# A change to a kernel

A Trainium2 kernel in raw Bass. Each change is traced through the code before it is run; then its result is given, and at the end why.

## The inputs

From the reference program:

~~~python
kernel_name = 'mk_dlrm_tower_d1_rec_r8_9862b5'
~~~

The reference program's inputs, by name, type and shape:

~~~text
dense_ctx: float32 [2048, 16]
ids: int32 [2048, 27]
tbl_0: float32 [125000, 128]
tbl_1: float32 [12500, 128]
tbl_2: float32 [12500, 128]
tbl_3: float32 [1250, 128]
tbl_4: float32 [1000, 128]
tbl_5: float32 [1000, 128]
tbl_6: float32 [12500, 128]
tbl_7: float32 [1000, 128]
tbl_8: float32 [12500, 128]
tbl_9: float32 [12500, 128]
tbl_10: float32 [1250, 128]
tbl_11: float32 [1000, 128]
tbl_12: float32 [1250, 128]
tbl_13: float32 [1000, 128]
tbl_14: float32 [1250, 128]
tbl_15: float32 [12500, 128]
tbl_16: float32 [1000, 128]
tbl_17: float32 [12500, 128]
tbl_18: float32 [1000, 128]
tbl_19: float32 [1250, 128]
tbl_20: float32 [1250, 128]
tbl_21: float32 [1000, 128]
tbl_22: float32 [1000, 128]
tbl_23: float32 [1000, 128]
tbl_24: float32 [1250, 128]
tbl_25: float32 [1000, 128]
tbl_26: float32 [1000, 128]
W_top1: float32 [367, 512]
b_top1: float32 [512]
W_top2: float32 [512, 256]
b_top2: float32 [256]
W_top3: float32 [256, 1]
~~~

## The kernel

This version passes the check below. Lines that stand in the diff are not repeated here, as marked.

~~~python
import concourse.bass as bass
from concourse import mybir
from contextlib import ExitStack
BATCH = 2048
FEATURES = 27
TABLE_ROWS = [125000, 12500, 12500, 1250, 1000, 1000, 12500, 1000, 12500, 12500, 1250, 1000, 1250, 1000, 1250, 12500,
              1000, 12500, 1000, 1250, 1250, 1000, 1000, 1000, 1250, 1000, 1000]
DIM = 128
DENSE = 16
# ... lines 10 to 21 stand in the diff
GROUP = 4
LANE = CHUNK // GROUP
HALVES = CHUNK // P
COLS = GROUP * FEATURES
HALF_LANE = LANE // HALVES
DIST = (FEATURES - 1) // 2
N_TILES = (9, 9, 8)
K_TILES = len(N_TILES)
# ... lines 30 to 46 stand in the diff
GATHER_BANKS = 2
# ... lines 48 to 100 stand in the diff
    o1_tiles, o2_tiles = HIDDEN1 // P, HIDDEN2 // P
    LAYER_BANKS = 2
    TILES_PER_BANK = o1_tiles // LAYER_BANKS
    with ExitStack() as ctx:
        def sbuf(name, shape, dt=fp32):
            return ctx.enter_context(nc.sbuf_tensor(name, shape, dt))
        def psum(name):
# ... lines 108 to 114 stand in the diff
        table_hi = sbuf("table_hi", [LOOKUP_PARTS, N_LOOKUP, PART_ROWS, DIM], fp32r)
        table_lo = sbuf("table_lo", [LOOKUP_PARTS, N_LOOKUP, PART_ROWS, DIM], fp32r)
        row_number_int = sbuf("row_number_int", [P, PART_ROWS], i32)
        row_number = sbuf("row_number", [P, PART_ROWS])
# ... lines 119 to 131 stand in the diff
        b1_sb = sbuf("b1_sb", [P, o1_tiles])
        b2_sb = sbuf("b2_sb", [P, o2_tiles])
        h1 = sbuf("h1", [P, o1_tiles, CHUNK])
        h2 = sbuf("h2", [P, o2_tiles, CHUNK])
        y_sb = sbuf("y_sb", [1, CHUNK])
        gather_ps = [psum(f"gather_ps{i}") for i in range(GATHER_BANKS)]
        lookup_ps = [psum(f"lookup_ps{i}")[:, 0:CHUNK] for i in range(LOOKUP_BANKS)]
        gram_ps = [psum(f"gram_ps{i}") for i in range(2)]
        layer_ps = [psum(f"layer_ps{i}") for i in range(LAYER_BANKS)]
        w1_in = semaphore("w1_in")
        weights_in = semaphore("weights_in")
        ident_zero = semaphore("ident_zero")
        consts_ready = semaphore("consts_ready")
        row_number_ready = semaphore("row_number_ready")
        stage_in = [semaphore(f"stage_in{i}") for i in range(STAGES)]
        table_hi_ready = semaphore("table_hi_ready")
        table_lo_ready = semaphore("table_lo_ready")
        index_ready = [semaphore(f"index_ready{p}") for p in range(2)]
        rows_in = [semaphore(f"rows_in{g}") for g in range(len(SLOTS))]
        transposed = semaphore("transposed")
        gather_out = semaphore("gather_out")
        ids_ready = [semaphore(f"ids_ready{part}") for part in range(ID_PARTS)]
        unit_ready = semaphore("unit_ready")
        unit_free = semaphore("unit_free")
        lookup_out = semaphore("lookup_out")
        gram_full = semaphore("gram_full")
        gram_out_act = semaphore("gram_out_act")
        gram_out_dve = semaphore("gram_out_dve")
        x_written = semaphore("x_written")
        z_ready = semaphore("z_ready")
        z_cleared = semaphore("z_cleared")
        z_hi_ready = semaphore("z_hi_ready")
        z_split = semaphore("z_split")
        w1_hi_ready = semaphore("w1_hi_ready")
        w1_split = semaphore("w1_split")
        l1_full = semaphore("l1_full")
        h1_ready = semaphore("h1_ready")
        l2_full = semaphore("l2_full")
        h2_ready = semaphore("h2_ready")
        l3_full = semaphore("l3_full")
        y_ready = semaphore("y_ready")
        y_stored = semaphore("y_stored")
        sp_passed = semaphore("sp_passed")
        pool_passed = semaphore("pool_passed")
        act_passed = semaphore("act_passed")
        ROWS_FREE = len(SLOTS)
        GATHER_FREE = GATHER_BANKS
# ... lines 179 to 185 stand in the diff
        def settle(engine):
            passed = {nc.sync: sp_passed, nc.gpsimd: pool_passed, nc.scalar: act_passed}
# ... lines 188 to 197 stand in the diff
            sp.sem_inc(x_written, DMA_FREE)
            sp.sem_inc(z_ready, DMA_FREE)
            def load_index(c, p):
                src = ids[bass.ds(c * CHUNK, CHUNK), :].rearrange("(h p) f -> p h f", p=P)
                sp.dma_start(index[p][:, :, :], src).then_inc(index_ready[p], 16)
            def load_ids(c, part):
                src = lookup_ids[part * TABLES_PER_PART:(part + 1) * TABLES_PER_PART, bass.ds(c * CHUNK, CHUNK)]
# ... lines 205 to 292 stand in the diff
            def gathers(c, p, use):
                pool.wait_ge(index_ready[p], (use + 1) * 16)
                settle(pool)
                for k in range(N_GATHERS):
                    h, g = divmod(k, len(SLOTS))
                    pool.wait_ge(transposed, c * N_GATHERS + k + 1)
                    settle(pool)
                    for j, n in enumerate(SLOTS[g]):
                        f = ORDER[n]
                        pool.indirect_dma_start(
                            rows[g][:, j * DIM:(j + 1) * DIM], None, tables[f],
                            bass.IndirectOffsetOnAxis(index[p][:, h, f:f + 1], 0)).then_inc(rows_in[g], 16)
            nc.gpsimd.iota(row_number_int[:, :], [[1, PART_ROWS]], base=0, channel_multiplier=PART_ROWS
                           ).then_inc(consts_ready, 1)
            nc.gpsimd.memset(identity[:, :], 0.0).then_inc(ident_zero, 1)
            pool.wait_ge(ident_zero, 1)
            nc.gpsimd.affine_select(out=identity[:, :], in_=identity[:, :], compare_op=ALU.not_equal, fill=1.0,
                                    base=0, pattern=[[-1, P]], channel_multiplier=1).then_inc(consts_ready, 1)
            with pool.Fori(0, N_CHUNKS // 2) as i:
                gathers(i * 2, 0, i)
                gathers(i * 2 + 1, 1, i)
        @block.tensor
        def _(pe):
            pe.sem_inc(transposed, ROWS_FREE)
            pe.sem_inc(unit_free, UNIT_RING)
            pe.sem_inc(l1_full, LAYER_BANKS)
            def gather(c, k):
                g = k % len(SLOTS)
                pe.wait_ge(rows_in[g], (c * HALVES + k // len(SLOTS) + 1) * 16 * len(SLOTS[g]))
                pe.wait_ge(gather_out, c * N_GATHERS + k + 1)
                for j in range(len(SLOTS[g])):
                    last = nc.tensor.transpose(gather_ps[k % GATHER_BANKS][:, j * P:(j + 1) * P],
                                               rows[g][:, j * DIM:(j + 1) * DIM], identity[:, :])
                last.then_inc(transposed, 1)
            def lookup_unit(c, u):
                k, part = divmod(u, UNITS_PER_TABLE)
                if part == 0:
                    pe.wait_ge(lookup_out, c * N_LOOKUP + k + 1)
                pe.wait_ge(unit_ready, c * N_UNITS + u + 1)
                for r in range(UNIT_ROWS):
                    row = part * UNIT_ROWS + r
                    for table in (table_hi, table_lo):
                        last = nc.tensor.matmul(lookup_ps[k % LOOKUP_BANKS], table[:, k, row, :],
                                                one_hot[u % UNIT_RING][:, r, :],
                                                start=(row == 0 and table is table_hi),
# ... lines 338 to 345 stand in the diff
                for t in range(T_PER_BANK):
                    group = emb[p][:, b * T_PER_BANK + t, :, :].rearrange("d f s -> d (f s)")
                    last = nc.tensor.matmul(gram_ps[b % 2][0:COLS, t * COLS:(t + 1) * COLS], group, group,
# ... lines 349 to 355 stand in the diff
                        o = bank * TILES_PER_BANK + j
                        halves = ((w1_hi, z_hi), (w1_hi, z_lo), (w1_lo, z_hi))
                        products = [(k, w_half, z_half) for k in range(K_TILES) for w_half, z_half in halves]
                        for n, (k, w_half, z_half) in enumerate(products):
                            last = nc.tensor.matmul(layer_ps[bank][:, j * CHUNK:(j + 1) * CHUNK],
                                                    w_half[0:K_ROWS[k], k, o * P:(o + 1) * P],
                                                    z_half[0:K_ROWS[k], k, :],
                                                    start=(n == 0), stop=(n == len(products) - 1))
                    last.then_inc(l1_full, 1)
            def layer2(c):
                for o in range(o2_tiles):
                    for k in range(o1_tiles):
                        if o == 0 and k % TILES_PER_BANK == 0:
                            pe.wait_ge(h1_ready, c * LAYER_BANKS + k // TILES_PER_BANK + 1)
                        last = nc.tensor.matmul(layer_ps[o][:, 0:CHUNK], w2_sb[:, k, o * P:(o + 1) * P], h1[:, k, :],
                                                start=(k == 0), stop=(k == o1_tiles - 1))
                    last.then_inc(l2_full, 1)
            def layer3(c):
                for k in range(o2_tiles):
                    pe.wait_ge(h2_ready, c * o2_tiles + k + 1)
                    last = nc.tensor.matmul(layer_ps[0][0:1, 0:CHUNK], w3_sb[:, k:k + 1], h2[:, k, :],
                                            start=(k == 0), stop=(k == o2_tiles - 1))
                last.then_inc(l3_full, 1)
            def run(c0, p0, order):
                for what, c, k in order:
                    if what == "gram":
                        gram_bank(c0 + c, (p0 + c) % 2, k)
                    elif what == "gather":
                        gather(c0 + c, k)
                    elif what == "unit":
                        lookup_unit(c0 + c, k)
                    elif what == "layer1":
                        layer1(c0 + c)
                    elif what == "layer2":
                        layer2(c0 + c)
                    elif what == "layer3":
                        layer3(c0 + c)
            pe.wait_ge(consts_ready, 2)
            for what, c, k in first_order():
                if what == "gather":
                    gather(c, k)
                else:
                    if c == 0 and k % UNITS_PER_TABLE == 0:
# ... lines 399 to 409 stand in the diff
            act.sem_inc(gather_out, GATHER_FREE)
            act.sem_inc(lookup_out, LOOKUP_FREE)
            act.sem_inc(gram_out_act, GRAM_FREE)
            act.sem_inc(y_ready, 1)
            act.sem_inc(y_stored, DMA_FREE)
            def copy_gather(c, p, k):
                h, g = divmod(k, len(SLOTS))
                n0, n = SLOTS[g][0], len(SLOTS[g])
                act.wait_ge(transposed, c * N_GATHERS + k + 1 + ROWS_FREE)
                dst = emb[p][:, h * HALF_LANE:(h + 1) * HALF_LANE, n0:n0 + n, :].rearrange("d t f s -> d f t s")
                src = gather_ps[k % GATHER_BANKS][:, 0:n * P].rearrange("d (f t s) -> d f t s", f=n, s=GROUP)
                nc.scalar.activation(dst, src, ACT.Copy).then_inc(gather_out, 1)
            def copy_lookup(c, p, k):
                act.wait_ge(unit_free, c * N_UNITS + (k + 1) * UNITS_PER_TABLE + UNIT_RING)
                src = lookup_ps[k % LOOKUP_BANKS].rearrange("d (t s) -> d t s", s=GROUP)
                nc.scalar.activation(emb[p][:, :, len(GATHER) + k, :], src, ACT.Copy).then_inc(lookup_out, 1)
            def relu1(c):
                for bank in range(LAYER_BANKS):
                    act.wait_ge(l1_full, (c + 1) * LAYER_BANKS + bank + 1)
                    for j in range(TILES_PER_BANK):
                        o = bank * TILES_PER_BANK + j
                        last = nc.scalar.activation(h1[:, o, :], layer_ps[bank][:, j * CHUNK:(j + 1) * CHUNK],
                                                    ACT.Relu, bias=b1_sb[:, o:o + 1])
                    last.then_inc(h1_ready, 1)
            def relu2(c):
                for o in range(o2_tiles):
                    act.wait_ge(l2_full, c * o2_tiles + o + 1)
                    nc.scalar.activation(h2[:, o, :], layer_ps[o][:, 0:CHUNK], ACT.Relu, bias=b2_sb[:, o:o + 1]
                                         ).then_inc(h2_ready, 1)
            def copy_y(c):
                act.wait_ge(l3_full, c + 1)
                act.wait_ge(y_stored, c * 16 + DMA_FREE)
                nc.scalar.activation(y_sb[:, :], layer_ps[0][0:1, 0:CHUNK], ACT.Copy).then_inc(y_ready, 1)
                act.wait_ge(y_ready, c + 2)
                settle(act)
                act.dma_start(y_out[bass.ds(c * CHUNK, CHUNK), :].rearrange("b o -> o b"),
                              y_sb[:, :]).then_inc(y_stored, 16)
# ... lines 447 to 454 stand in the diff
                    elif what == "gather":
                        copy_gather(c0 + c, (p0 + c) % 2, k)
                    elif what == "unit":
                        if k % UNITS_PER_TABLE == UNITS_PER_TABLE - 1:
                            copy_lookup(c0 + c, (p0 + c) % 2, k // UNITS_PER_TABLE)
                    elif what == "layer1":
                        relu1(c0 + c)
                    elif what == "layer2":
                        relu2(c0 + c)
# ... lines 464 to 497 stand in the diff
                    dve.wait_ge(ids_ready[u // UNITS_PER_PART], (c + 1) * 16)
                dve.wait_ge(unit_free, c * N_UNITS + u + 1)
                table_ids = ids_all[u // UNITS_PER_PART][0:LOOKUP_PARTS, k % TABLES_PER_PART, :]
                for r in range(UNIT_ROWS):
                    row = part * UNIT_ROWS + r
                    last = nc.vector.tensor_scalar(one_hot[u % UNIT_RING][:, r, :], table_ids,
                                                   row_number[0:LOOKUP_PARTS, row:row + 1], None, ALU.is_equal)
                last.then_inc(unit_ready, 1)
            def table_low(k):
                dve.wait_ge(table_hi_ready, k + 1)
                nc.vector.tensor_tensor(table_lo[:, k, :, :].rearrange("p r d -> p (r d)"), stage(k % STAGES),
                                        table_hi[:, k, :, :].rearrange("p r d -> p (r d)").bitcast(fp32),
# ... lines 510 to 515 stand in the diff
                                        ).then_inc(z_split, 1)
# ... lines 517 to 524 stand in the diff
                    elif what == "unit":
                        ahead, u = divmod(k + UNIT_RING, N_UNITS)
                        if end is None or (c + ahead) * N_UNITS + u < end:
                            make_unit(c0 + c + ahead, u)
                    elif what == "split":
                        split_z(c0 + c)
            nc.vector.memset(z[:, :, :], 0.0).then_inc(z_cleared, 1)
# ... lines 532 to 552 stand in the diff
    for k in range(K_TILES):
        n0 = sum(N_TILES[:k])
        elements = [n * (FEATURES + 1) + d for n in range(n0, n0 + N_TILES[k]) for d in range(1, DIST + 1)]
        if k == 2:
            elements += [n * (FEATURES + 1) + DIST + 1 for n in range(DIST)]
        for m, n in (divmod(e, FEATURES) for e in elements):
            hi, lo = max(ORDER[n], ORDER[m]), min(ORDER[n], ORDER[m])
            order.append(hi * (hi - 1) // 2 + lo)
        order += list(range(dense, dense + DENSE_ROWS[k]))
        dense += DENSE_ROWS[k]
    return order
def kernel(**inputs):
    import numpy as np
    import concourse.bacc as bacc
    from concourse.bass_utils import run_bass_kernel_spmd
    def columns(v):
        return np.ascontiguousarray(np.asarray(v).reshape(-1, P).T)
    ids = (np.asarray(inputs["ids"]).reshape(N_CHUNKS, GROUP, LANE, FEATURES).transpose(0, 2, 1, 3)
           .reshape(BATCH, FEATURES))
    nc = bacc.Bacc("TRN2", target_bir_lowering=False, num_devices=1, dynamic_dma_scratch_size=8192)
    arrays = {
        "dense_t": np.ascontiguousarray(np.asarray(inputs["dense_ctx"]).T),
        "ids": np.ascontiguousarray(ids),
        "lookup_ids": np.ascontiguousarray(ids.T[LOOKUP]),
        "w1": np.ascontiguousarray(np.asarray(inputs["W_top1"])[layer1_row_order()]),
        "b1": columns(inputs["b_top1"]),
        "w2": np.asarray(inputs["W_top2"]),
        "b2": columns(inputs["b_top2"]),
        "w3": columns(inputs["W_top3"]),
    }
    for f in range(FEATURES):
        arrays[f"tbl_{f}"] = np.asarray(inputs[f"tbl_{f}"])
    aps = {k: nc.dram_tensor(k, v.shape, mybir.dt.from_np(v.dtype), kind="ExternalInput").ap()
           for k, v in arrays.items()}
    y = nc.dram_tensor("y", (BATCH, 1), mybir.dt.float32, kind="ExternalOutput").ap()
    dlrm_tower(nc, aps["dense_t"], aps["ids"], aps["lookup_ids"], [aps[f"tbl_{f}"] for f in range(FEATURES)],
               aps["w1"], aps["b1"], aps["w2"], aps["b2"], aps["w3"], y)
    result = run_bass_kernel_spmd(nc, [arrays], core_ids=[0])
    return result.results[0]["y"]
~~~

## The check

Each version is built for the chip and then run in the instruction-level simulator with its race detector on. The run must end, and the outputs must be finite and agree with the reference within bounds. A version can fail by a data race, a semaphore race, a deadlock, NaN or inf, wrong values, a read of memory that it has not written, or a refusal by the build. The simulator fills memory that was never written with NaN and refuses most reads of bytes that still belong to an earlier tile.

## Change 1, to the kernel above

~~~diff
--- before.py
+++ after.py
@@ -10,12 +10,14 @@
 HIDDEN1 = 512
 HIDDEN2 = 256
 P = 128
-N_LOOKUP = 8
+N_LOOKUP = 10
 LOOKUP_ROWS = min(TABLE_ROWS)
 LOOKUP = [f for f in range(FEATURES) if TABLE_ROWS[f] == LOOKUP_ROWS][:N_LOOKUP]
 GATHER = [f for f in range(FEATURES) if f not in LOOKUP]
 PART_ROWS = 8
 LOOKUP_PARTS = LOOKUP_ROWS // PART_ROWS
+EVEN_PARTS = LOOKUP_PARTS // 16 * 16
+TABLE_LOADS = 2 * 16
 ORDER = GATHER + LOOKUP
 CHUNK = 256
 N_CHUNKS = BATCH // CHUNK
@@ -30,17 +32,18 @@
 PAIR_ROWS = N_TILES[0] * DIST
 DENSE_ROWS = (P - PAIR_ROWS, DENSE - (P - PAIR_ROWS), 0)
 K_ROWS = tuple(PAIR_ROWS + d for d in DENSE_ROWS)
-F_PER_SLOT = 4
-SLOTS = [list(range(f, min(f + F_PER_SLOT, len(GATHER)))) for f in range(0, len(GATHER), F_PER_SLOT)]
+SLOT_SIZES = (4, 4, 3, 3, 3)
+SLOTS = [list(range(sum(SLOT_SIZES[:g]), sum(SLOT_SIZES[:g + 1]))) for g in range(len(SLOT_SIZES))]
 N_GATHERS = HALVES * len(SLOTS)
 T_PER_BANK = 4
 N_GRAMS = LANE // T_PER_BANK
+HALF_GRAMS = N_GRAMS // HALVES
 GRAMS_EACH = N_GRAMS // 2
 UNIT_ROWS = 2
 UNITS_PER_TABLE = PART_ROWS // UNIT_ROWS
 N_UNITS = N_LOOKUP * UNITS_PER_TABLE
-UNIT_RING = 8
-ID_PARTS = 2
+UNIT_RING = 4
+ID_PARTS = 5
 TABLES_PER_PART = N_LOOKUP // ID_PARTS
 UNITS_PER_PART = N_UNITS // ID_PARTS
 LOOKUP_BANKS = 2
@@ -48,53 +51,38 @@
 STAGES = 4
 TABLES_AHEAD = 2
 LAYERS = ("layer1", "layer2", "layer3")
-EARLY_UNITS = 24
-UNITS_PER_GATHER = 5
-GATHERS_IN_GRAM = 4
-SPLIT_AFTER = 19
-LAYERS_AFTER = (22, 23)
+EARLY_UNITS = 12
+SPLIT_AT = 0.5
+LAYERS_AT = (0.66, 0.80, 0.92)
+GRAMS_FROM, GRAMS_TO = 0.12, 0.56
+def merged(*timed):
+    return [event for at, event in sorted((pair for events in timed for pair in events), key=lambda pair: pair[0])]
+def spread(events, first=0.0, end=1.0, offset=0.5):
+    return [(first + (end - first) * (n + offset) / len(events), event) for n, event in enumerate(events)]
+def grams_of(c, h):
+    return [("gram", c, h * HALF_GRAMS + b) for b in range(HALF_GRAMS)]
+def gathers_of(c, h):
+    return [("gather", c, h * len(SLOTS) + g) for g in range(len(SLOTS))]
 def first_order():
-    order, gathers = [], 0
-    for k in range(N_UNITS + EARLY_UNITS):
-        order.append(("unit", k // N_UNITS, k % N_UNITS))
-        while gathers < N_GATHERS and (gathers + 1.5) * UNITS_PER_GATHER <= k + 1:
-            order.append(("gather", 0, gathers))
-            gathers += 1
-    return order + [("gather", 0, k) for k in range(gathers, N_GATHERS)]
-def gram_order(c, units, gathers):
-    order, u, g = [], 0, 0
-    for b in range(N_GRAMS):
-        order.append(("gram", c, b))
-        while (b + 1) * units >= (u + 1) * N_GRAMS:
-            order.append(("unit", c + 1, EARLY_UNITS + u))
-            u += 1
-        if (b + 1) * (gathers + 1) >= (g + 1) * N_GRAMS and g < gathers:
-            order.append(("gather", c + 1, g))
-            g += 1
-    return order
-def step_order(c):
-    order, g = gram_order(c, N_UNITS - EARLY_UNITS, GATHERS_IN_GRAM), GATHERS_IN_GRAM
-    for u in range(EARLY_UNITS):
-        order.append(("unit", c + 2, u))
-        if (u + 1) * (N_GATHERS - GATHERS_IN_GRAM) >= (g - GATHERS_IN_GRAM + 1) * (EARLY_UNITS - 1) and g < N_GATHERS:
-            order.append(("gather", c + 1, g))
-            g += 1
-        if u == SPLIT_AFTER:
-            order.append(("split", c, None))
-        if u in LAYERS_AFTER:
-            order.append((LAYERS[LAYERS_AFTER.index(u)], c, None))
-    return order + [("layer3", c, None)]
+    return merged(spread([("unit", 0, u) for u in range(N_UNITS)]), spread(gathers_of(0, 0), 0.05, 0.75))
+def half_order(c, h):
+    if h == 0:
+        return merged(spread([("unit", c, u) for u in range(EARLY_UNITS, N_UNITS)]), spread(gathers_of(c, 0), offset=0.6),
+                      spread(grams_of(c - 1, 1), GRAMS_FROM, GRAMS_TO))
+    events = [spread([("unit", c + 1, u) for u in range(EARLY_UNITS)]), spread(gathers_of(c, 1), offset=0.6),
+              spread(grams_of(c, 0), GRAMS_FROM, GRAMS_TO)]
+    if c > 0:
+        events.append([(SPLIT_AT, ("split", c - 1, None))])
+        events.append(list(zip(LAYERS_AT, [(layer, c - 1, None) for layer in LAYERS])))
+    return merged(*events)
 def last_order():
-    c, half, slots = N_CHUNKS - 2, N_GRAMS // HALVES, len(SLOTS)
-    order = gram_order(c, 0, 2)
-    order += [("unit", c + 1, u) for u in range(EARLY_UNITS, N_UNITS)]
-    order += [("gather", c + 1, k) for k in range(2, slots)]
-    order += [("gram", c + 1, b) for b in range(half)]
-    order.append(("split", c, None))
-    order += [("gather", c + 1, k) for k in range(slots, N_GATHERS)]
-    order += [("gram", c + 1, b) for b in range(half, N_GRAMS)]
-    order += [(layer, c, None) for layer in LAYERS]
-    return order + [(part, c + 1, None) for part in ("split",) + LAYERS]
+    c = N_CHUNKS - 1
+    order = half_order(c, 0)
+    order += merged(spread(gathers_of(c, 1), offset=0.9), spread(grams_of(c, 0), 0.0, 0.5))
+    order.append(("split", c - 1, None))
+    order += grams_of(c, 1)
+    order += [(layer, c - 1, None) for layer in LAYERS]
+    return order + [(part, c, None) for part in ("split",) + LAYERS]
 def dlrm_tower(nc, dense_t, ids, lookup_ids, tables, w1, b1, w2, b2, w3, y_out):
     fp32, fp32r, i32 = mybir.dt.float32, mybir.dt.float32r, mybir.dt.int32
     ALU, ACT = mybir.AluOpType, mybir.ActivationFunctionType
@@ -108,7 +96,7 @@
             return ctx.enter_context(nc.psum_tensor(name, [P, 512], fp32))
         def semaphore(name):
             return ctx.enter_context(nc.semaphore(name))
-        x_dram = nc.dram_tensor("gram_dram", [FEATURES, FEATURES, GROUP, LANE], fp32, kind="Internal").ap()
+        x_dram = nc.dram_tensor("gram_dram", [2, FEATURES, FEATURES, GROUP, LANE], fp32, kind="Internal").ap()
         identity = sbuf("identity", [P, P])
         index = [sbuf(f"index{p}", [P, HALVES, FEATURES], i32) for p in range(2)]
         rows = [sbuf(f"rows{g}", [P, len(SLOTS[g]) * DIM]) for g in range(len(SLOTS))]
@@ -119,13 +107,14 @@
         ids_all = [sbuf(f"ids_all{part}", [P, TABLES_PER_PART, CHUNK], i32) for part in range(ID_PARTS)]
         one_hot = [sbuf(f"one_hot{i}", [LOOKUP_PARTS, UNIT_ROWS, CHUNK], fp32r) for i in range(UNIT_RING)]
         emb = [sbuf(f"emb{p}", [P, LANE, FEATURES, GROUP]) for p in range(2)]
-        gram = sbuf("gram", [COLS, FEATURES, GROUP, LANE])
+        gram = sbuf("gram", [COLS, FEATURES, GROUP, HALF_LANE])
         z = sbuf("z", [P, K_TILES, CHUNK])
         z_hi = sbuf("z_hi", [P, K_TILES, CHUNK], fp32r)
         z_lo = sbuf("z_lo", [P, K_TILES, CHUNK], fp32r)
         w1_hi = sbuf("w1_hi", [P, K_TILES, HIDDEN1], fp32r)
         w1_lo = sbuf("w1_lo", [P, K_TILES, HIDDEN1], fp32r)
-        w1_flat = emb[0][:, :, :, :].rearrange("p t f s -> p (t f s)")[:, 0:K_TILES * HIDDEN1]
+        STAGE_COLS = STAGES * PART_ROWS * DIM
+        w1_flat = emb[1][:, :, :, :].rearrange("p t f s -> p (t f s)")[:, STAGE_COLS:STAGE_COLS + K_TILES * HIDDEN1]
         w1_sb = w1_flat.rearrange("p (k o) -> p k o", k=K_TILES)
         w2_sb = sbuf("w2_sb", [P, o1_tiles, HIDDEN2])
         w3_sb = sbuf("w3_sb", [P, o2_tiles])
@@ -179,7 +168,9 @@
         LOOKUP_FREE = LOOKUP_BANKS
         GRAM_FREE = 1
         DMA_FREE = 16
-        W1_LOADS = 16 * K_TILES
+        SPLIT_FREE = 1
+        W1_EVEN = PAIR_ROWS // 16 * 16 - 16
+        W1_LOADS = 2 * 16 * K_TILES
         WEIGHT_LOADS = 16 * 4
         X_WRITES = 16 * GROUP
         Z_READS = 16 * (K_TILES + 3)
@@ -188,10 +179,12 @@
             engine.sem_inc(passed[engine], 1)
         def copy_grams(copy, b, done):
             src = gram_ps[b % 2][0:COLS, 0:T_PER_BANK * COLS].rearrange("m (t n s) -> m n s t", s=GROUP, n=FEATURES)
-            copy(gram[:, :, :, b * T_PER_BANK:(b + 1) * T_PER_BANK], src).then_inc(done, 1)
+            t = b % HALF_GRAMS * T_PER_BANK
+            copy(gram[:, :, :, t:t + T_PER_BANK], src).then_inc(done, 1)
         def stage(i):
             flat = emb[1][:, :, :, :].rearrange("p t f s -> p (t f s)")
             return flat[0:LOOKUP_PARTS, i * PART_ROWS * DIM:(i + 1) * PART_ROWS * DIM]
+        loop_order = [event for c in (1, 2) for h in range(HALVES) for event in half_order(c, h)]
         block = ctx.enter_context(nc.Block())
         @block.sync
         def _(sp):
@@ -205,88 +198,90 @@
                 sp.dma_start(ids_all[part][:, :, :], src.partition_broadcast(P)).then_inc(ids_ready[part], 16)
             def load_table(k):
                 src = tables[LOOKUP[k]].rearrange("(p r) d -> p (r d)", r=PART_ROWS)
-                sp.dma_start(stage(k % STAGES), src).then_inc(stage_in[k % STAGES], 16)
+                for part in (slice(0, EVEN_PARTS), slice(EVEN_PARTS, LOOKUP_PARTS)):
+                    sp.dma_start(stage(k % STAGES)[part, :], src[part, :]).then_inc(stage_in[k % STAGES], 16)
+            def prefetch_ids(c, part):
+                sp.wait_ge(unit_ready, (c - 1) * N_UNITS + (part + 1) * UNITS_PER_PART)
+                settle(sp)
+                load_ids(c, part)
+            def prefetch_index(c, p):
+                sp.wait_ge(transposed, (c - 1) * N_GATHERS + ROWS_FREE)
+                settle(sp)
+                load_index(c, p)
+            def load_dense(c):
+                sp.wait_ge(z_split, c + SPLIT_FREE)
+                settle(sp)
+                sp.dma_start(z[PAIR_ROWS:K_ROWS[0], 0, :],
+                             dense_t[0:DENSE_ROWS[0], bass.ds(c * CHUNK, CHUNK)]).then_inc(z_ready, 16)
+                sp.dma_start(z[PAIR_ROWS:K_ROWS[1], 1, :],
+                             dense_t[DENSE_ROWS[0]:DENSE, bass.ds(c * CHUNK, CHUNK)]).then_inc(z_ready, 16)
+            def store_grams(c, p, h):
+                sp.wait_ge(gram_out_act, c * GRAMS_EACH + (h + 1) * GRAMS_EACH // HALVES + GRAM_FREE)
+                sp.wait_ge(gram_out_dve, c * GRAMS_EACH + (h + 1) * GRAMS_EACH // HALVES + GRAM_FREE)
+                settle(sp)
+                t_half = slice(h * HALF_LANE, (h + 1) * HALF_LANE)
+                for s in range(GROUP):
+                    sp.dma_start(x_dram[p, :, :, s, t_half], gram[s:COLS:GROUP, :, s, :]).then_inc(x_written, 16)
+            def load_pairs(c, p):
+                sp.wait_ge(x_written, (c + 1) * HALVES * X_WRITES + DMA_FREE)
+                settle(sp)
+                diagonal, base = (FEATURES + 1) * CHUNK, p * FEATURES * FEATURES * CHUNK
+                for k in range(K_TILES):
+                    src = bass.AP(x_dram.tensor, base + sum(N_TILES[:k]) * diagonal + CHUNK,
+                                  [[diagonal, N_TILES[k]], [CHUNK, DIST], [1, CHUNK]])
+                    sp.dma_start(z[0:N_TILES[k] * DIST, k, :], src).then_inc(z_ready, 16)
+                src = bass.AP(x_dram.tensor, base + (DIST + 1) * CHUNK, [[diagonal, DIST], [1, CHUNK]])
+                sp.dma_start(z[N_TILES[2] * DIST:PAIR_ROWS, 2, :], src).then_inc(z_ready, 16)
             load_index(0, 0)
+            load_table(0)
+            load_ids(0, 0)
+            load_table(1)
             k0 = 0
             for k in range(K_TILES):
-                sp.dma_start(w1_sb[0:K_ROWS[k], k, :], w1[k0:k0 + K_ROWS[k], :]).then_inc(w1_in, 16)
+                for part in (slice(0, W1_EVEN), slice(W1_EVEN, K_ROWS[k])):
+                    sp.dma_start(w1_sb[part, k, :], w1[k0 + part.start:k0 + part.stop, :]).then_inc(w1_in, 16)
                 k0 += K_ROWS[k]
-            load_ids(0, 0)
-            load_table(0)
-            load_table(1)
-            load_ids(0, 1)
             for k in range(2, STAGES):
                 load_table(k)
+                load_ids(0, k - 1)
             load_index(1, 1)
             for k in range(STAGES, N_LOOKUP):
                 sp.wait_ge(table_hi_ready, k - STAGES + 1)
                 sp.wait_ge(table_lo_ready, k - STAGES + 1)
                 load_table(k)
+                if k - 1 < ID_PARTS:
+                    load_ids(0, k - 1)
             for part in range(ID_PARTS):
-                sp.wait_ge(unit_ready, (part + 1) * UNITS_PER_PART)
-                load_ids(1, part)
+                prefetch_ids(1, part)
             sp.dma_start(w2_sb[:, :, :], w2.rearrange("(k p) o -> p k o", p=P)).then_inc(weights_in, 16)
             sp.dma_start(w3_sb[:, :], w3).then_inc(weights_in, 16)
             sp.dma_start(b1_sb[:, :], b1).then_inc(weights_in, 16)
             sp.dma_start(b2_sb[:, :], b2).then_inc(weights_in, 16)
-            def prefetch(c, p):
-                for part in range(ID_PARTS):
-                    sp.wait_ge(unit_ready, (c - 1) * N_UNITS + (part + 1) * UNITS_PER_PART)
-                    settle(sp)
-                    load_ids(c, part)
-                sp.wait_ge(transposed, (c - 1) * N_GATHERS + ROWS_FREE)
-                settle(sp)
-                load_index(c, p)
-            def load_dense(c):
-                sp.wait_ge(l1_full, (c + 1) * LAYER_BANKS)
-                settle(sp)
-                sp.dma_start(z[PAIR_ROWS:K_ROWS[0], 0, :],
-                             dense_t[0:DENSE_ROWS[0], bass.ds(c * CHUNK, CHUNK)]).then_inc(z_ready, 16)
-                sp.dma_start(z[PAIR_ROWS:K_ROWS[1], 1, :],
-                             dense_t[DENSE_ROWS[0]:DENSE, bass.ds(c * CHUNK, CHUNK)]).then_inc(z_ready, 16)
-            def store_grams(c):
-                sp.wait_ge(gram_out_act, (c + 1) * GRAMS_EACH + GRAM_FREE)
-                sp.wait_ge(gram_out_dve, (c + 1) * GRAMS_EACH + GRAM_FREE)
-                settle(sp)
-                sp.wait_ge(z_ready, c * Z_READS + DMA_FREE)
-                settle(sp)
-                for s in range(GROUP):
-                    sp.dma_start(x_dram[:, :, s, :], gram[s:COLS:GROUP, :, s, :]
-                                 ).then_inc(x_written, 16)
-            def load_pairs(c):
-                sp.wait_ge(x_written, (c + 1) * X_WRITES + DMA_FREE)
-                settle(sp)
-                diagonal = (FEATURES + 1) * CHUNK
-                for k in range(K_TILES):
-                    src = bass.AP(x_dram.tensor, sum(N_TILES[:k]) * diagonal + CHUNK,
-                                  [[diagonal, N_TILES[k]], [CHUNK, DIST], [1, CHUNK]])
-                    sp.dma_start(z[0:N_TILES[k] * DIST, k, :], src).then_inc(z_ready, 16)
-                src = bass.AP(x_dram.tensor, (DIST + 1) * CHUNK, [[diagonal, DIST], [1, CHUNK]])
-                sp.dma_start(z[N_TILES[2] * DIST:PAIR_ROWS, 2, :], src).then_inc(z_ready, 16)
+            store_grams(0, 0, 0)
+            sp.wait_ge(z_cleared, 1)
             def step(c, p):
-                prefetch(c + 2, p)
-                store_grams(c)
-                load_dense(c)
-                load_pairs(c)
-            sp.wait_ge(z_cleared, 1)
+                prefetch_index(c + 1, 1 - p)
+                for part in range(ID_PARTS // 2):
+                    prefetch_ids(c + 1, part)
+                store_grams(c - 1, 1 - p, 1)
+                load_dense(c - 1)
+                load_pairs(c - 1, 1 - p)
+                for part in range(ID_PARTS // 2, ID_PARTS):
+                    prefetch_ids(c + 1, part)
+                sp.wait_ge(z_ready, (c - 1) * Z_READS + DMA_FREE)
+                store_grams(c, p, 0)
             with sp.Fori(0, N_CHUNKS // 2 - 1) as i:
-                step(i * 2, 0)
                 step(i * 2 + 1, 1)
-            store_grams(N_CHUNKS - 2)
-            load_dense(N_CHUNKS - 2)
-            load_pairs(N_CHUNKS - 2)
+                step(i * 2 + 2, 0)
             last = N_CHUNKS - 1
-            sp.wait_ge(z_ready, last * Z_READS + DMA_FREE)
+            store_grams(last - 1, 0, 1)
+            load_dense(last - 1)
+            load_pairs(last - 1, 0)
+            sp.wait_ge(z_ready, (last - 1) * Z_READS + DMA_FREE)
             for h in range(HALVES):
-                sp.wait_ge(gram_out_act, last * GRAMS_EACH + (h + 1) * GRAMS_EACH // HALVES + GRAM_FREE)
-                sp.wait_ge(gram_out_dve, last * GRAMS_EACH + (h + 1) * GRAMS_EACH // HALVES + GRAM_FREE)
-                t_half = slice(h * HALF_LANE, (h + 1) * HALF_LANE)
-                for s in range(GROUP):
-                    sp.dma_start(x_dram[:, :, s, t_half], gram[s:COLS:GROUP, :, s, t_half]
-                                 ).then_inc(x_written, 16)
+                store_grams(last, 1, h)
             load_dense(last)
-            sp.wait_ge(x_written, N_CHUNKS * X_WRITES + (HALVES - 1) * X_WRITES + DMA_FREE)
-            load_pairs(last)
+            load_pairs(last, 1)
             sp.wait_ge(y_stored, 16 * N_CHUNKS + DMA_FREE)
         @block.gpsimd
         def _(pool):
@@ -338,8 +333,8 @@
                                                 stop=(row == PART_ROWS - 1 and table is table_lo))
                 last.then_inc(unit_free, 1)
             def gram_bank(c, p, b):
-                if b % (N_GRAMS // HALVES) == 0:
-                    h = b // (N_GRAMS // HALVES)
+                if b % HALF_GRAMS == 0:
+                    h = b // HALF_GRAMS
                     pe.wait_ge(gather_out, (c * HALVES + h + 1) * len(SLOTS) + GATHER_FREE)
                     pe.wait_ge(lookup_out, (c + 1) * N_LOOKUP + LOOKUP_FREE)
                 pe.wait_ge(gram_out_dve if b % 2 else gram_out_act, c * GRAMS_EACH + b // 2 + 1)
@@ -349,7 +344,7 @@
                                             start=True, stop=True)
                 last.then_inc(gram_full, 1)
             def layer1(c):
-                pe.wait_ge(z_split, c + 1)
+                pe.wait_ge(z_split, c + 1 + SPLIT_FREE)
                 pe.wait_ge(y_ready, c + 1)
                 for bank in range(LAYER_BANKS):
                     for j in range(TILES_PER_BANK):
@@ -399,11 +394,11 @@
                         pe.wait_ge(table_hi_ready, k // UNITS_PER_TABLE + 1)
                         pe.wait_ge(table_lo_ready, k // UNITS_PER_TABLE + 1)
                     lookup_unit(c, k)
+            run(0, 0, half_order(0, 1))
             pe.wait_ge(weights_in, WEIGHT_LOADS)
             pe.wait_ge(w1_split, 1)
             with pe.Fori(0, N_CHUNKS // 2 - 1) as i:
-                run(i * 2, 0, step_order(0))
-                run(i * 2, 0, step_order(1))
+                run(i * 2, 0, loop_order)
             run(0, 0, last_order())
         @block.scalar
         def _(act):
@@ -447,8 +442,8 @@
             def run(c0, p0, order):
                 for what, c, k in order:
                     if what == "gram":
-                        if k == 0:
-                            act.wait_ge(x_written, (c0 + c) * X_WRITES + DMA_FREE)
+                        if k % HALF_GRAMS == 0:
+                            act.wait_ge(x_written, ((c0 + c) * HALVES + k // HALF_GRAMS) * X_WRITES + DMA_FREE)
                         if k % 2 == 0:
                             act.wait_ge(gram_full, (c0 + c) * N_GRAMS + k + 1)
                             copy_grams(nc.scalar.copy, k, gram_out_act)
@@ -464,34 +459,34 @@
                     elif what == "layer3":
                         copy_y(c0 + c)
             def table_high(k):
-                act.wait_ge(stage_in[k % STAGES], (k // STAGES + 1) * 16)
+                act.wait_ge(stage_in[k % STAGES], (k // STAGES + 1) * TABLE_LOADS)
                 nc.scalar.activation(table_hi[:, k, :, :].rearrange("p r d -> p (r d)"), stage(k % STAGES), ACT.Copy
                                      ).then_inc(table_hi_ready, 1)
+            for n in range(TABLES_AHEAD):
+                table_high(n)
             act.wait_ge(w1_in, W1_LOADS)
             for k in range(K_TILES):
                 last = nc.scalar.activation(w1_hi[0:K_ROWS[k], k, :], w1_sb[0:K_ROWS[k], k, :], ACT.Copy)
             last.then_inc(w1_hi_ready, 1)
-            for n in range(TABLES_AHEAD):
-                table_high(n)
             for what, c, k in first_order():
                 table, part = divmod(k, UNITS_PER_TABLE)
                 if what == "gather":
                     copy_gather(c, c, k)
                 elif part == UNITS_PER_TABLE - 1:
-                    if c == 0 and table + TABLES_AHEAD < N_LOOKUP:
+                    if table + TABLES_AHEAD < N_LOOKUP:
                         table_high(table + TABLES_AHEAD)
-                    if c == 1:
-                        act.wait_ge(table_lo_ready, N_LOOKUP)
                     copy_lookup(c, c, table)
+            act.wait_ge(table_lo_ready, N_LOOKUP)
+            act.wait_ge(w1_split, 1)
+            run(0, 0, half_order(0, 1))
             act.wait_ge(weights_in, WEIGHT_LOADS)
-            act.wait_ge(w1_split, 1)
             with act.Fori(0, N_CHUNKS // 2 - 1) as i:
-                run(i * 2, 0, step_order(0))
-                run(i * 2, 0, step_order(1))
+                run(i * 2, 0, loop_order)
             run(0, 0, last_order())
         @block.vector
         def _(dve):
             dve.sem_inc(gram_out_dve, GRAM_FREE)
+            dve.sem_inc(z_split, SPLIT_FREE)
             def make_unit(c, u):
                 k, part = divmod(u, UNITS_PER_TABLE)
                 if u % UNITS_PER_PART == 0:
@@ -510,6 +505,7 @@
                                         ALU.subtract).then_inc(table_lo_ready, 1)
             def split_z(c):
                 dve.wait_ge(z_ready, (c + 1) * Z_READS + DMA_FREE)
+                dve.wait_ge(l1_full, (c + 1) * LAYER_BANKS)
                 nc.vector.tensor_copy(z_hi[:, :, :], z[:, :, :]).then_inc(z_hi_ready, 1)
                 dve.wait_ge(z_hi_ready, c + 1)
                 nc.vector.tensor_tensor(z_lo[:, :, :], z[:, :, :], z_hi[:, :, :].bitcast(fp32), ALU.subtract
@@ -517,8 +513,8 @@
             def run(c0, order, end=None):
                 for what, c, k in order:
                     if what == "gram":
-                        if k == 0:
-                            dve.wait_ge(x_written, (c0 + c) * X_WRITES + DMA_FREE)
+                        if k % HALF_GRAMS == 0:
+                            dve.wait_ge(x_written, ((c0 + c) * HALVES + k // HALF_GRAMS) * X_WRITES + DMA_FREE)
                         if k % 2 == 1:
                             dve.wait_ge(gram_full, (c0 + c) * N_GRAMS + k + 1)
                             copy_grams(nc.vector.tensor_copy, k, gram_out_dve)
@@ -532,21 +528,21 @@
             dve.wait_ge(consts_ready, 1)
             nc.vector.tensor_copy(row_number[:, :], row_number_int[:, :]).then_inc(row_number_ready, 1)
             dve.wait_ge(row_number_ready, 1)
-            dve.wait_ge(w1_hi_ready, 1)
-            for k in range(K_TILES):
-                last = nc.vector.tensor_tensor(w1_lo[0:K_ROWS[k], k, :], w1_sb[0:K_ROWS[k], k, :],
-                                               w1_hi[0:K_ROWS[k], k, :].bitcast(fp32), ALU.subtract)
-            last.then_inc(w1_split, 1)
             for k in range(N_LOOKUP):
+                if k == TABLES_AHEAD:
+                    dve.wait_ge(w1_hi_ready, 1)
+                    for n in range(K_TILES):
+                        last = nc.vector.tensor_tensor(w1_lo[0:K_ROWS[n], n, :], w1_sb[0:K_ROWS[n], n, :],
+                                                       w1_hi[0:K_ROWS[n], n, :].bitcast(fp32), ALU.subtract)
+                    last.then_inc(w1_split, 1)
                 table_low(k)
                 for u in range(k * UNITS_PER_TABLE, (k + 1) * UNITS_PER_TABLE):
                     make_unit(0, u)
-            for u in range(EARLY_UNITS + UNIT_RING):
+            for u in range(UNIT_RING):
                 make_unit(1, u)
-            dve.wait_ge(w1_split, 1)
+            run(0, half_order(0, 1))
             with dve.Fori(0, N_CHUNKS // 2 - 1) as i:
-                run(i * 2, step_order(0))
-                run(i * 2, step_order(1))
+                run(i * 2, loop_order)
             run(0, last_order(), N_CHUNKS * N_UNITS)
 def layer1_row_order():
     order, dense = [], FEATURES * (FEATURES - 1) // 2
~~~

### Trace

**Step 1, the hunks in order.**
- Constants: N_LOOKUP 10; 17 gathered tables in slots of 4,4,3,3,3; UNIT_RING 4; ID_PARTS 5; EARLY_UNITS 12; HALF_GRAMS 8.
- Orders: `first_order`, `half_order` and `last_order` rebuilt in half-chunks by sorted times.
- `x_dram` gains a leading 2; `gram` shrinks to HALF_LANE; `w1_flat` moves from emb[0] to emb[1] behind the stages.
- `z_split` gains an initial 1; W1_LOADS 96; `copy_grams` wraps with `b % HALF_GRAMS`.
- SP: table and w1 loads split in two; `prefetch_ids`, `prefetch_index`, `store_grams(c, p, h)`, a new step.
- PE, ACT, DVE: waits per half, w1 split moved, a run of `half_order(0, 1)` before the loop.

**Step 2, shapes.** TABLE_ROWS holds twelve 1000s, so ten lookups exist and GATHER has 17; 4+4+3+3+3 = 17. LOOKUP_PARTS is 125 and EVEN_PARTS 112. N_UNITS 40, UNITS_PER_PART 8, TABLES_PER_PART 2, N_GATHERS 10. Ring parities hold: 40 % 4, 10 % 2 lookup banks and 10 % 2 gather banks are all 0. `layer1_row_order` uses ORDER, so it follows the new table order.

**Step 3, space.** Per-partition changes: tables +16384, ids +2048, rows -1024, one_hot -8192, gram -13824, in all -4608 bytes. The printed buffers total about 211984 bytes, below the about 212,800 left even after a 16 KiB scratch, and less than the passing version. PSUM stays at 2+2+2+2 banks.

**Step 4, does w1 in emb[1] collide?** Stages take columns 0..4095 and w1 4096..5631 of 6912. The first writes of emb[1] as embeddings are ACT's `copy_lookup(1, ...)` in `half_order(0, 1)`. Before that run ACT has `act.wait_ge(table_lo_ready, N_LOOKUP)` and `act.wait_ge(w1_split, 1)`, so DVE's reads are over, and ACT's own reads too, since DVE had waited on `table_hi_ready` and `w1_hi_ready` before those increments. `first_order` holds only chunk 0, hence only emb[0]. The removed DVE wait on w1_split guarded nothing there: DVE does not read w1_lo, and PE still waits for it before the loop.

**Step 5, startup counts.** Each table is two DMAs, 32, and ACT waits `(k // STAGES + 1) * TABLE_LOADS`. Table 4 is issued only after hi and lo of table 0, so it cannot fill the first count. The w1 rows are 0:96 and 96:K_ROWS, six DMAs, 96. ids parts 0, 1, 2, then 3 at k=4 and 4 at k=5: all five. Could DVE's `w1_hi_ready` wait at k=2 lock up? ACT does tables 0 and 1, then w1_hi, all before `first_order`; the w1 DMAs need no wait. PE's gather 0 falls at 0.12, after unit 4, which needs only table 1. Table 9 is made at table 7's last unit. No cycle.

**Step 6, unit ring.** DVE makes 0..39, then (1,0..3) at unit_free 41..44, that is after PE units 36..39 of chunk 0. `half_order(0, 1)` has units (1,0..11), so DVE makes (1,4..15). The loop's (1,12..39) makes (1,16..39) and (2,0..3). `last_order` units 12..39 stop at 320 through `end`. Each unit is made once.

**Step 7, ids and index.** Step c waits unit_ready for 40c+8 and 40c+16 before the first two parts. DVE has already made (c,0..15), so this passes before grams are needed. Unit (c+1,0) is made at PE unit (c,36), after those loads can issue. Parts 2..4 need 40c+40, which needs only parts 0..1 of c+1 already loaded. `prefetch_index(c + 1, 1 - p)` waits for transposed 10c+5, meaning all gathers of chunk c-1, the former user of index[1-p]. Chunks 2..7 are covered.

**Step 8, gram halves.** `gram` is written for half 0 at x_written 128c+16 and for half 1 at 128c+80. Each store adds 64, so each reuse waits for the previous store in full. For c=0 the values are 16 and 80; for c=7, 912 and 976. `store_grams` waits 8c+5 and 8c+9 on both engines, starting from 1; eight grams per half give four to each. The next half's copies cannot run before the store, so the count is exact. The destination slice is [27,27,32], matching `gram[s:COLS:GROUP, :, s, :]`.

**Step 9, can x_dram[p] be overwritten under a read?** `store_grams(c, p, 0)` needs `load_pairs(c-2)` finished. The wait is z_ready (c-1)*96+16, while chunk c-1's loads are in flight on the same semaphore. Could partial increments meet it? Before those loads, `load_dense(c-1)` waited z_split ≥ c, so split c-2 was done, and that split had waited z_ready for exactly (c-1)*96+16. The value was already reached; for c=1 it is the initial 16. The in-flight loads read the other buffer. `load_pairs(c)` waits 128(c+1)+16 and its base is p*27*27*256. This closes.

**Step 10, z, z_hi, z_lo.** z is rewritten after z_split c+1, when both DVE reads are done. The old l1_full wait on SP protected z_hi and z_lo; `split_z` now has `dve.wait_ge(l1_full, (c + 1) * LAYER_BANKS)`. For c=6 that is 14, initial 2 plus six layers of 2, and layers(5) are in the loop. Layer1 waits z_split c+2. The z memset precedes through z_cleared.

**Step 11, emb reuse.** Chunk c's first lookup copy is in `half_order(c-1, 1)`; grams (c-2,15) lie in `half_order(c-1, 0)`, earlier on PE. The Trainium skill's TensorE page says matmuls complete in program order, so unit_free covers them. Gathers (c,5..9) write lanes 32..63 while grams (c,0..7) read 0..31. `gram_bank` waits gather_out (2c+h+1)*5+2 and lookup_out 10(c+1)+2; both sets come earlier in the common order.

**Step 12, the tail and cycles.** Loop steps are c=1..6. Then SP stores (6,1), loads 6, stores (7,0) and (7,1), loads 7. Engines run grams (6,8..15), (7,0..7), split 6, (7,8..15), layers 6, split 7. Of these stores split 6 needs only store (6,1); store (7,0) does not wait for layers 6. `load_dense(7)` needs split 6. In a loop step, split c-1 at 0.5 needs the pairs of c-1, whose grams ended one half earlier. No cycle appears. Prologue weights are issued before `store_grams(0, 0, 0)`, and PE waits for them only after its own `half_order(0, 1)`.

**Step 13, weighing.** No fault followed from a printed line. The riskiest access is the store into x_dram[p] beside in-flight pair loads, closed by `sp.wait_ge(z_split, c + SPLIT_FREE)` with the z_ready wait. Remaining risk lies in how the detector treats that wait and in register use inside SP's loop. The forecast is a pass.

Verdict before the run: it passes the check (chance of passing: 84 in 100).

### Result

The version passed the check. It also gave the right result on a Trainium2 chip.

## Why change 1 passed

A near version failed with a data race:

~~~text
RaceCondition: Single-core race (core 0)
WRITE(z_hi) without proper synchronization with prior op READ(z_hi) which is PE instruction #2370, but this WRITE is only synchronized with PE instructions through #2340.
Prior Instruction I-2598 :  PE Matmult out=[dt.float32@layer_ps1_set+256:[[512, 128], [1, 256]]] in=[dt.float32r@z_hi_set:[[768, 128], [1, 256]], dt.float32r@w1_lo_set+384:[[1536, 128], [1, 128]]] start_tensor_calc=False stop_tensor_calc=False tile_size=(128, 128) tile_position=(0, 0) 
Current Instruction I-4062 : DVE TensorCopy wait:S[z_ready]>=784 out=[dt.float32r@z_hi_set:[[768, 128], [1, 768]]] in=[dt.float32@z_set:[[768, 128], [1, 768]]]  update:S[z_hi_ready]++1
~~~

From that version to this one:

~~~diff
--- before.py
+++ after.py
@@ -311,4 +311,5 @@
             pe.sem_inc(transposed, ROWS_FREE)
             pe.sem_inc(unit_free, UNIT_RING)
+            pe.sem_inc(l1_full, LAYER_BANKS)
             def gather(c, k):
                 g = k % len(SLOTS)
@@ -420,5 +421,5 @@
             def relu1(c):
                 for bank in range(LAYER_BANKS):
-                    act.wait_ge(l1_full, c * LAYER_BANKS + bank + 1)
+                    act.wait_ge(l1_full, (c + 1) * LAYER_BANKS + bank + 1)
                     for j in range(TILES_PER_BANK):
                         o = bank * TILES_PER_BANK + j
@@ -505,4 +506,5 @@
             def split_z(c):
                 dve.wait_ge(z_ready, (c + 1) * Z_READS + DMA_FREE)
+                dve.wait_ge(l1_full, (c + 1) * LAYER_BANKS)
                 nc.vector.tensor_copy(z_hi[:, :, :], z[:, :, :]).then_inc(z_hi_ready, 1)
                 dve.wait_ge(z_hi_ready, c + 1)
~~~

The weak place is the reuse of the single `z_hi` and `z_lo` after this change drops SP's `sp.wait_ge(l1_full, (c + 1) * LAYER_BANKS)` from `load_dense`. SP now waits only on `z_split`, which shows that DVE has finished with `z`, not that PE has finished reading `z_hi`.

`last_order` ends with grams (7,8..15), layers 6, split 7, then layers 7. The pair loads for chunk 7 depend on grams, so `z_ready` can be full while `layer1(6)` still runs.

The near version shows this. Its DVE copy waits `z_ready` >= 784 = 8*96+16, so it is `split_z(7)`. The conflicting read is a `layer1` matmul, by order likely that of chunk 6: `w1_lo` offset 384 and `layer_ps1` offset 256 give o = 3, k = 0. DVE was ordered only through PE #2340, the read is #2370.

Here `dve.wait_ge(l1_full, (c + 1) * LAYER_BANKS)` asks for 16 at c = 7. That is the initial 2 plus two per bank pair for layers 0..6, so `layer1(6)` is complete. `relu1` shifts its wait by the same 2.

The deciding rule, from the code and the message, is that a buffer's writer must wait for its last reader on another engine. The Trainium skill's PSUM page adds that an increment attached to the matmul fires on completion.

The trace in hindsight. The forecast was right. Step 10 decided it: it named the removed SP wait, what it protected, and the DVE line that replaces it. It worked c = 6 (14 = 2 + 12); the pair in the message is c = 7, where the line gives 16.

Step 7 is false in "Parts 2..4 need 40c+40, which needs only parts 0..1 of c+1 already loaded". The waits are 40c+24, 40c+32 and 40c+40; they count chunk c's units, made from chunk c's ids, so no part of c+1 is needed. The conclusion stands.

Step 13 put the greatest risk on `x_dram`, not on `z_hi`. The pass settles its two doubts, the detector's view of the `z_ready` wait and the registers of SP's loop.

To carry over. When a change moves or drops a cross-engine wait, list each buffer it protected indirectly, and check for each that the writer still waits on its last reader, above all in the tail, where the units that order the engines in the loop have run out.
